# A change to a kernel

A Trainium2 kernel in raw Bass. Each change is traced through the code before it is run; then its result is given, and at the end why.

## The inputs

The reference program's inputs, by name, type and shape:

~~~text
L0_attn_hidden_states: float32 [2, 1024, 512]
L0_attn_Wq: float32 [384, 512]
L0_attn_Wk: float32 [384, 512]
L0_attn_Wv: float32 [384, 512]
L0_attn_Wo: float32 [512, 384]
L0_attn_Wb: float32 [6, 512]
L0_attn_Wa: float32 [6, 512]
L0_attn_Wg: float32 [384, 512]
L0_attn_conv_q: float32 [384, 4]
L0_attn_conv_k: float32 [384, 4]
L0_attn_conv_v: float32 [384, 4]
L0_attn_o_norm_w: float32 [64]
L0_attn_A_log: float32 [6]
L0_attn_dt_bias: float32 [6]
L0_ffn_gate_W_packed: int32 [4096, 256]
L0_ffn_gate_scales: float32 [4096, 16]
L0_ffn_up_W_packed: int32 [4096, 256]
L0_ffn_up_scales: float32 [4096, 16]
L0_ffn_down_W_packed: int32 [512, 2048]
L0_ffn_down_scales: float32 [512, 128]
L1_attn_wq_d: float32 [512, 64]
L1_attn_wkv_d: float32 [512, 64]
L1_attn_wq_u: float32 [64, 256]
L1_attn_wk_u: float32 [64, 256]
L1_attn_wv_u: float32 [64, 512]
L1_attn_wo: float32 [512, 512]
L1_ffn_w_gate: float32 [512, 2048]
L1_ffn_w_up: float32 [512, 2048]
L1_ffn_w_down: float32 [2048, 512]
~~~

## The kernel

This version passes the check below. Parts that the changes do not touch are left out, as marked.

~~~python
from contextlib import ExitStack
import numpy as np
import concourse.bass as bass
from concourse import mybir
F32 = mybir.dt.float32
F32R = mybir.dt.float32r
F16 = mybir.dt.float16
BF16 = mybir.dt.bfloat16
I32 = mybir.dt.int32
ALU = mybir.AluOpType
ACT = mybir.ActivationFunctionType
AX = mybir.AxisListType
P = 128
BATCH, SEQ, DIM = 2, 1024, 512
TOKENS = BATCH * SEQ
TILES = TOKENS // P
KT = DIM // P
TB = 512
# ... lines 19 to 32 left out
    def sb(self, name, shape, dt=F32):
        return self.stack.enter_context(self.nc.sbuf_tensor(f"{self.prefix}_{name}", shape, dt))
    def ps(self, name, shape, dt=F32):
        return self.stack.enter_context(self.nc.psum_tensor(f"{self.prefix}_{name}", shape, dt))
    def sem(self, name):
        self.sems.append(self.nc.alloc_semaphore(name=f"{self.prefix}_{name}"))
        return self.sems[-1]
    def block(self):
        return self.stack.enter_context(self.nc.Block())
def matmul3(pe, out, w_hi, w_lo, x_hi, x_lo, start, stop):
    pe.matmul(out, w_hi, x_hi, start=start, stop=False)
    pe.matmul(out, w_hi, x_lo, start=False, stop=False)
    return pe.matmul(out, w_lo, x_hi, start=False, stop=stop)
# ... lines 46 to 49 left out
def normalise(nc, prefix, stream, ident, feat_hi, feat_lo, feature_tiles):
    with Scope(nc, prefix) as s:
        raw = s.sb("raw_stats", [P, TILES, 6])
        mean, gap, var = (s.sb(x, [P, TILES]) for x in ("mean", "gap", "var"))
# ... lines 54 to 56 left out
        turned = [s.ps(f"turned{b}", [P, KT, P]) for b in range(2)]
# ... lines 58 to 69 left out
        def _(dve):
# ... lines 71 to 90 left out
            def low(i, b):
                dve.wait_ge(hi_done, i + 1)
                cols = bass.ts(i, P)
# ... lines 94 to 121 left out
def nvfp4_feed_forward(nc, stream, feat_hi, feat_lo, codes, scales):
    with Scope(nc, "fp4") as s:
# ... lines 124 to 130 left out
        hidden = s.sb("hidden", [P, 2, TB])
# ... lines 132 to 138 left out
        w_hi_done, w_lo_done = s.sem("w_hi_done"), s.sem("w_lo_done")
# ... lines 140 to 147 left out
        def _(sp):
            def load(group):
                sp.dma_start(words[:], codes[bass.ds(group, 1), :, :].rearrange("g p c -> (g p) c")).then_inc(loaded, 16)
                src = scales[bass.ds(group, 1), :, :]
                rows = bass.AP(tensor=src.tensor, offset=src.offset,
                               ap=[[FP4_COLS, P // 16], [0, 16], [1, FP4_COLS]])
                sp.dma_start(scale[:], rows).then_inc(loaded, 16)
# ... lines 155 to 176 left out
        def _(dve):
# ... lines 178 to 186 left out
            def add(n, tb):
# ... lines 188 to 191 left out
            def body(it, first, last):
                for t in range(STEPS):
                    n = STEPS * it + t
                    b, tb = t // BLOCKS, t % BLOCKS
                    for c in range(2):
                        chunk = 2 * n + c
# ... lines 198 to 202 left out
                    for c in range(2):
                        chunk = 2 * n + c
# ... lines 205 to 228 left out
        def _(act):
# ... lines 230 to 236 left out
            def body(it, last):
                for t in range(STEPS):
                    n = STEPS * it + t
                    b, tb = t // BLOCKS, t % BLOCKS
                    for c in range(2):
                        chunk = 2 * n + c
# ... lines 243 to 245 left out
                    for c in range(2):
                        chunk = 2 * n + c
# ... lines 248 to 258 left out
        def _(pe):
            pe.sem_inc(down_done, 2 * SUB)
            def gate_up(n, group, b, tb):
                pe.wait_ge(w_hi_done, 2 * group + 4)
                pe.wait_ge(w_lo_done, 2 * group + 4)
                cols = slice(tb * TB, (tb + 1) * TB)
                for c in range(2):
                    for part, ps in ((0, gate_ps[c]), (1, up_ps[c])):
# ... lines 267 to 274 left out
                        last.then_inc((gate_done, up_done)[part], 1)
            def down(n, b, t):
                pe.wait_ge(h_hi_done, 2 * n + 4)
                pe.wait_ge(h_lo_done, 2 * n + 4)
                for j in range(SUB):
                    pe.wait_ge(added, SUB * n + j + 1)
                    rows = slice(j * P, (j + 1) * P)
# ... lines 282 to 294 left out
            with pe.Fori(0, LOOPS - 1) as it:
                body(it, False)
            body(LOOPS - 1, True)
HEADS0, HEAD_DIM0, CONV = 6, 64, 4
KEY = HEADS0 * HEAD_DIM0
CT = KEY // P
CHUNK = P
CHUNKS = SEQ // CHUNK
BH = BATCH * HEADS0
LOGITS = 2 * HEADS0
GATE_COLS = KEY + LOGITS
LEVELS = 6
# ... lines 307 to 313 stand in the diff
def project_conv(nc, feat_hi, feat_lo, w_qkv, conv_w, qkv):
    with Scope(nc, "pc") as s:
        taps = s.sb("taps", [P, CT * 3 * CONV])
        w32 = [s.sb(f"w32_{q}", [P, KT * P]) for q in range(3)]
# ... lines 318 to 325 stand in the diff
        product_done, copied = s.sem("product_done"), s.sem("copied")
        taps_done, silu_done = s.sem("taps_done"), s.sem("silu_done")
        block = s.block()
# ... lines 329 to 339 stand in the diff
        @block.scalar
        def _(act):
            act.preload_act_table(ACT.Silu)
            act.sem_inc(copied, BLOCKS)
            def high_weights(tile, q):
                act.wait_ge(arrived_w[q], 16 * tile + 16)
                act.wait_ge(product_done, 4 * (3 * tile + q) + 4)
                act.copy(w_hi[q][:], w32[q][:]).then_inc(w_hi_done, 1)
            def body(tile, last):
                for q in range(3):
                    n = 3 * tile + q
                    if not (last and q == 2):
                        high_weights(tile + (q == 2), (q + 1) % 3)
                    act.wait_ge(taps_done, 4 * n + 4)
                    for blk in range(BLOCKS):
                        act.wait_ge(product_done, 4 * n + blk + 13)
                        b, half = divmod(blk, SEQ // TB)
# ... lines 357 to 364 stand in the diff
            body(CT - 1, True)
        @block.vector
        def _(dve):
            dve.sem_inc(taps_done, 4)
            dve.wait_ge(arrived, 16)
            dve.wait_ge(zeroed, 1)
            def low_weights(tile, q):
                dve.wait_ge(w_hi_done, 3 * tile + q + 1)
                dve.tensor_tensor(w_lo[q][:], w32[q][:], w_hi[q][:].bitcast(F32),
                                  ALU.subtract).then_inc(w_lo_done, 1)
            def body(tile, last):
                for q in range(3):
                    n = 3 * tile + q
# ... lines 378 to 384 stand in the diff
                        src = padded[:, :, i:i + SEQ]
                        if i == 0:
                            dve.tensor_scalar(row, src, tap, None, ALU.mult).then_inc(taps_done, 1)
                        else:
                            dve.wait_ge(taps_done, 4 * n + 4 + i)
                            dve.scalar_tensor_tensor(out=row, in0=src, scalar=tap, in1=row,
                                                     op0=ALU.mult, op1=ALU.add).then_inc(taps_done, 1)
            low_weights(0, 0)
            with dve.Fori(0, CT - 1) as tile:
                body(tile, False)
            body(CT - 1, True)
        @block.tensor
        def _(pe):
            pe.sem_inc(product_done, 12)
            with pe.Fori(0, CT) as tile:
                for q in range(3):
                    n = 3 * tile + q
                    pe.wait_ge(w_lo_done, n + 1)
                    for blk in range(BLOCKS):
                        pe.wait_ge(copied, 4 * n + blk + 1)
                        cols = slice(blk * TB, (blk + 1) * TB)
# ... lines 406 to 410 left out
def gates_and_decays(nc, feat_hi, feat_lo, w_gate, head_rows, gate, beta, decay):
    with Scope(nc, "gd") as s:
        w32 = s.sb("w32", [P, KT, GATE_COLS])
        w_hi, w_lo = s.sb("w_hi", [P, KT, GATE_COLS], F32R), s.sb("w_lo", [P, KT, GATE_COLS], F32R)
        rows = s.sb("rows", [P, KEY + 2 * HEADS0])
# ... lines 416 to 419 left out
        banks = [s.ps(f"bank{b}", [P, GATE_COLS]) for b in range(2)]
        arrived = s.sem("arrived")
        w_hi_done, w_lo_done = s.sem("w_hi_done"), s.sem("w_lo_done")
        tiled, product_done, silu_done, logits_done, weighted = (
            s.sem(x) for x in ("tiled", "product_done", "silu_done", "logits_done", "weighted"))
# ... lines 425 to 427 left out
        def _(sp):
            sp.dma_start(w32[:], w_gate.rearrange("k p n -> p k n")).then_inc(arrived, 16)
            sp.dma_start(rows[:], head_rows.partition_broadcast(P)).then_inc(arrived, 16)
        @block.gpsimd
        def _(pool):
            with pool.Fori(0, TILES // 2) as i:
                for b in range(2):
                    pool.wait_ge(product_done, 2 * i + b + 1)
                    cols = bass.ts(2 * i + b, P)
                    pool.tensor_copy(tile_hi[:, b], feat_hi[:, :, cols]).then_inc(tiled, 1)
                    pool.tensor_copy(tile_lo[:, b], feat_lo[:, :, cols]).then_inc(tiled, 1)
# ... lines 439 to 451 left out
        def _(act):
            act.preload_act_table(ACT.Silu)
            act.sem_inc(logits_done, 2)
            act.wait_ge(arrived, 32)
            act.copy(w_hi[:], w32[:]).then_inc(w_hi_done, 1)
            with act.Fori(0, TILES // 2) as i:
                for b in range(2):
                    act.wait_ge(product_done, 2 * i + b + 3)
                    at = bass.ds(2 * i + b, 1)
                    act.activation(gate[:, at, 0:KEY], banks[b][:, 0:KEY], ACT.Silu).then_inc(silu_done, 1)
                    act.copy(logits[:, at, :], banks[b][:, KEY:]).then_inc(logits_done, 1)
            act.preload_act_table_set("natural_log_exp_and_others")
            act.activation(rate[:], rows[:, KEY + HEADS0:], ACT.Exp).then_inc(act_step, 1)
# ... lines 465 to 471 left out
        def _(dve):
            dve.wait_ge(w_hi_done, 1)
            dve.tensor_tensor(w_lo[:], w32[:], w_hi[:].bitcast(F32), ALU.subtract).then_inc(w_lo_done, 1)
            norm_weight = rows[:, 0:KEY].rearrange("p (o n) -> p o n", o=1)
            with dve.Fori(0, TILES) as i:
                dve.wait_ge(silu_done, i + 1)
                row = gate[:, bass.ds(i, 1), 0:KEY]
                dve.tensor_tensor(row, row, norm_weight, ALU.mult).then_inc(weighted, 1)
# ... lines 480 to 482 left out
            dve.tensor_tensor(z, z, bias, ALU.add).then_inc(dve_step, 1)
# ... lines 484 to 487 left out
            dve.tensor_scalar(soft[:], soft[:], 1.0, None, ALU.add).then_inc(dve_step, 1)
            dve.tensor_scalar(beta[:], beta[:], 1.0, None, ALU.add).then_inc(dve_step, 1)
# ... lines 490 to 492 left out
            dve.scalar_tensor_tensor(out=soft[:], in0=z, scalar=0.0, in1=soft[:],
                                     op0=ALU.max, op1=ALU.add).then_inc(dve_step, 1)
            dve.wait_ge(dve_step, 6)
            spread = rate[:].rearrange("p (o h) -> p o h", o=1).broadcast_to([P, TILES, HEADS0])
            dve.tensor_tensor(decay[:], soft[:], spread, ALU.mult).then_inc(dve_step, 1)
            dve.wait_ge(dve_step, 7)
            dve.tensor_scalar(decay[:], decay[:], -1.0, None, ALU.mult).then_inc(dve_step, 1)
def delta_rule(nc, stream, ident, mask, hidden, qkv, beta, decay, w_out):
    with Scope(nc, "dr") as s:
# ... lines 502 to 515 stand in the diff
        w32 = g_cols[:].rearrange("p h t -> p (h t)").rearrange("p (k n) -> p k n", k=CT)
        e_g = s.sb("e_g", [P, 3, BH])
        minus_e_g = s.sb("minus_e_g", [P, BH])
# ... lines 519 to 535 stand in the diff
            s.sem(x) for x in ("y_ps", "z_ps", "w_ps", "u_ps", "o_ps", "state_ps", "o_turned", "out_ps"))
        e_g_done, squared, v_done, dec_done, fm_done, t0_done, w_done, o_squared, o_hi_done = (
            s.sem(x) for x in ("e_g_done", "squared", "v_done", "dec_done", "fm_done", "t0_done", "w_done",
                               "o_squared", "o_hi_done"))
        summed, normed, scaled, small, a_done, att_done, tt_done, y_done, t_done = (
            s.sem(x) for x in ("summed", "normed", "scaled", "small", "a_done", "att_done", "tt_done", "y_done", "t_done"))
        evens_done = s.sem("evens_done")
        u_done, state_done, o_summed, o_done, gated, o_lo_done, written = (
            s.sem(x) for x in ("u_done", "state_done", "o_summed", "o_done", "gated", "o_lo_done", "written"))
        block = s.block()
        def const(which, heads):
            return mask[:, which:which + 1, :].broadcast_to([P, heads, P])
        def fours(ap, f):
            return ap[:, 4 * f:4 * f + 4, :]
        def product_heads(ap, f):
            return ap[:, (slice(0, 8, 2), slice(1, 8, 2), slice(8, 12))[f], :]
        def bank_of_four(b):
            return banks[b][:].rearrange("p (h t) -> p h t", h=4)
        def bank_of_heads(b):
            return banks[b][:, 0:KEY].rearrange("p (h d) -> p h d", h=HEADS0)
        def heads(ap):
            if len(ap.shape) == 2:
                return ap.rearrange("p (h d) -> p h d", d=HEAD_DIM0)
            return ap.rearrange("p b (h d) -> p (b h) d", d=HEAD_DIM0)
        def along(ap, width):
            return ap.unsqueeze(2).broadcast_to([P, ap.shape[1], width])
        def tile_of(b, c):
            return bass.ds(b * CHUNKS + c, 1)
        def half_rows(h):
            return slice((h % 2) * HEAD_DIM0, (h % 2 + 1) * HEAD_DIM0)
# ... lines 566 to 576 stand in the diff
            pool.memset(state[:], 0.0).then_inc(const_done, 1)
            pool.wait_ge(const_done, 2)
            pool.wait_ge(w_lo_done, 1)
# ... lines 580 to 588 stand in the diff
                pool.wait_ge(now_done, 4 * c + 4)
                g_flat = g_now[:].rearrange("p b h -> p (b h)")
                beta_flat = beta_now[:].rearrange("p b h -> p (b h)")
                pool.tensor_tensor(g_cols[:], const(UPTO, BH), along(g_flat, P), ALU.mult).then_inc(g_cols_done, 1)
                pool.wait_ge(summed, 2 * c + 2)
                pool.tensor_tensor(norm[:], norm[:], power[:], ALU.pow).then_inc(norm_done, 1)
                pool.wait_ge(dec_done, 3 * c + 3)
                pool.tensor_tensor(a_t[:], att[:], const(BEFORE, BH), ALU.mult).then_inc(masked, 1)
# ... lines 597 to 602 stand in the diff
        @block.scalar
        def _(act):
            act.preload_act_table(ACT.Exp)
            act.wait_ge(arrived, 16)
            act.copy(w_hi[:], w32).then_inc(w_hi_done, 1)
            with act.Fori(0, CHUNKS) as c:
                for b in range(BATCH):
                    for part in range(2):
                        act.wait_ge(turned, 6 * c + 3 * b + part + 1)
                        act.activation(square[:, b, part, :], banks[3 * b + part][:, 0:KEY],
                                       ACT.Square).then_inc(squared, 1)
                    act.wait_ge(turned, 6 * c + 3 * b + 3)
                    act.copy(v_t[:, b, :], banks[3 * b + 2][:, 0:KEY]).then_inc(v_done, 1)
                act.wait_ge(sums_done, c + 1)
                act.activation(e_g[:], banks[6][:, 0:3 * BH], ACT.Exp).then_inc(e_g_done, 1)
                for f in range(FOURS):
                    act.wait_ge(dlog_done, 3 * c + f + 1)
                    act.activation(fours(att, f), bank_of_four(7 - f % 2), ACT.Exp).then_inc(dec_done, 1)
                for x in range(6):
                    act.wait_ge(fm_turned, 6 * c + x + 1)
                    act.copy(fm[:, x // 2, x % 2], banks[x][:, 0:KEY].rearrange("p (k t) -> p k t", k=CT))\
                       .then_inc(fm_done, 1)
# ... lines 625 to 630 stand in the diff
                       .then_inc(w_done, 1)
                for odd in range(2):
                    act.wait_ge(o_ps, 2 * c + odd + 1)
                    act.activation(o_square[:, odd, :], banks[2 + odd][:, 0:KEY], ACT.Square).then_inc(o_squared, 1)
                for b in range(BATCH):
                    act.wait_ge(o_turned, 2 * c + b + 1)
                    act.copy(o_hi[:, b], banks[5 + b][:, 0:KEY].rearrange("p (k t) -> p k t", k=CT))\
                       .then_inc(o_hi_done, 1)
        @block.vector
        def _(dve):
            dve.wait_ge(w_hi_done, 1)
            dve.tensor_tensor(w_lo[:], w32, w_hi[:].bitcast(F32), ALU.subtract).then_inc(w_lo_done, 1)
            dve.sem_inc(written, 2)
            dve.sem_inc(state_done, 2)
            with dve.Fori(0, CHUNKS) as c:
                dve.wait_ge(squared, 4 * c + 4)
                dve.tensor_reduce(norm[:].rearrange("p b a h -> p (b a h)"),
                                  square.rearrange("p b a (h d) -> p (b a h) d", d=HEAD_DIM0),
                                  AX.X, ALU.add).then_inc(summed, 1)
                dve.wait_ge(summed, 2 * c + 1)
                dve.tensor_scalar(norm[:], norm[:], 1e-6, None, ALU.add).then_inc(summed, 1)
                dve.wait_ge(norm_done, c + 1)
                dve.tensor_scalar(norm[:, :, 0, :], norm[:, :, 0, :], HEAD_DIM0 ** -0.5, None,
                                  ALU.mult).then_inc(small, 1)
                dve.wait_ge(e_g_done, c + 1)
                dve.tensor_scalar(minus_e_g[:], e_g[:, 0, :], -1.0, None, ALU.mult).then_inc(small, 1)
                dve.tensor_copy(e_end[0:HEAD_DIM0, :], e_g[0:HEAD_DIM0, 2, 0::2]).then_inc(small, 1)
                dve.tensor_copy(e_end[HEAD_DIM0:, :], e_g[HEAD_DIM0:, 2, 1::2]).then_inc(small, 1)
                dve.wait_ge(small, 4 * c + 4)
                for b in range(BATCH):
                    dve.tensor_tensor(heads(k_n[:, b, :]), bank_of_heads(3 * b + 1),
                                      along(norm[:, b, 1, :], HEAD_DIM0), ALU.mult).then_inc(normed, 1)
                    dve.tensor_tensor(heads(q_n[:, b, :]), bank_of_heads(3 * b),
# ... lines 664 to 670 stand in the diff
                    dve.wait_ge(kk_done, 3 * c + f + 1)
                    dve.tensor_tensor(product_heads(a_t, f), bank_of_four(f), product_heads(a_t, f), ALU.mult).then_inc(a_done, 1)
# ... lines 673 to 698 stand in the diff
                    dve.tensor_tensor(u_m[:, odd::2, :], bank_of_heads(odd),
                                      along(beta_flat[:, odd::2], HEAD_DIM0), ALU.mult).then_inc(u_done, 1)
                for odd in range(2):
                    dve.wait_ge(o_squared, 2 * c + odd + 1)
                dve.tensor_reduce(o_norm[:], heads(o_square[:]), AX.X, ALU.add).then_inc(o_summed, 1)
                dve.wait_ge(o_summed, 2 * c + 1)
                dve.tensor_scalar(o_norm[:], o_norm[:], 1.0 / HEAD_DIM0, EPS, ALU.mult, ALU.add).then_inc(o_summed, 1)
                dve.wait_ge(state_ps, c + 1)
                dve.tensor_tensor(state[:], state[:], along(e_end[:], HEAD_DIM0), ALU.mult).then_inc(state_done, 1)
                dve.wait_ge(state_done, 2 * c + 3)
                dve.tensor_tensor(state[:], state[:], banks[4][:, 0:KEY].rearrange("p (j d) -> p j d", j=PAIRS),
                                  ALU.add).then_inc(state_done, 1)
                dve.wait_ge(o_norm_done, c + 1)
                for odd in range(2):
                    dve.tensor_tensor(heads(o_n[:])[:, odd::2, :], bank_of_heads(2 + odd),
                                      along(o_norm[:, HEADS0 * odd:HEADS0 * (odd + 1)], HEAD_DIM0),
                                      ALU.mult).then_inc(o_done, 1)
                dve.wait_ge(o_done, 2 * c + 2)
                for b in range(BATCH):
                    row = o_n[:, b:b + 1, :]
                    dve.tensor_tensor(row, row, stream[:, tile_of(b, c), 0:KEY], ALU.mult).then_inc(gated, 1)
                for b in range(BATCH):
                    dve.wait_ge(o_hi_done, 2 * c + b + 1)
                    dve.tensor_tensor(o_lo[:, b], banks[5 + b][:, 0:KEY].rearrange("p (k t) -> p k t", k=CT),
                                      o_hi[:, b].bitcast(F32), ALU.subtract).then_inc(o_lo_done, 1)
                dve.wait_ge(residual_in, 32 * c + 32)
                for b in range(BATCH):
                    dve.wait_ge(out_ps, 2 * c + b + 1)
                    row = stream[:, tile_of(b, c), :]
                    bank = banks[(7, 0)[b]][:].rearrange("p (o n) -> p o n", o=1)
                    dve.tensor_tensor(row, row, bank, ALU.add).then_inc(written, 1)
        @block.tensor
# ... lines 731 to 742 stand in the diff
                for x, which in enumerate((UPTO, AFTER, ONES)):
                    last = pe.matmul(banks[6][:, BH * x:BH * (x + 1)], mask[:, which, :], g, start=True, stop=True)
                last.then_inc(sums_done, 1)
                pe.wait_ge(g_cols_done, c + 1)
                for f in range(FOURS):
                    if f == 1:
# ... lines 749 to 751 left out
                    pe.matmul(banks[7 - f % 2][:], mask[:, AFTER, :], fours(g_cols, f).rearrange("p h t -> p (h t)"),
                              start=True, stop=True).then_inc(dlog_done, 1)
                pe.wait_ge(v_done, 2 * c + 2)
                for x, (source, done, count) in enumerate((
                        (k_n, normed, 4 * c + 4), (k_n, normed, 4 * c + 4), (q_n, normed, 4 * c + 4),
                        (q_n, normed, 4 * c + 4), (q_g, scaled, 3 * c + 1), (q_g, scaled, 3 * c + 1))):
# ... lines 758 to 761 left out
                for kind, done in ((0, kk_done), (1, qk_done)):
                    pe.wait_ge(fm_done, 6 * c + 6)
                    for i in (0, 1, 2, 3, 4, 5, 6, 7, 8, 10, 9, 11):
                        b, h = divmod(i, HEADS0)
                        bank, col = (i % 2, i // 2) if i < 8 else (2, i - 8)
                        if i == 9:
                            pe.wait_ge(evens_done, 2 * c + kind + 1)
                        last = pe.matmul(banks[3 * kind + bank][:, col * P:(col + 1) * P],
                                         fm[half_rows(h), 0, b, h // 2, :], fm[half_rows(h), kind, b, h // 2, :],
                                         start=True, stop=True)
                        if i in (6, 7, 11):
                            last.then_inc(done, 1)
                        if i == 10:
                            last.then_inc(evens_done, 1)
# ... lines 776 to 818 stand in the diff
                    if i >= BH - 2:
                        last.then_inc(u_ps, 1)
                for i in range(BH):
                    b, h = divmod(i, HEADS0)
                    at = slice((i // 2) * HEAD_DIM0, (i // 2 + 1) * HEAD_DIM0)
                    pe.wait_ge(u_done, 2 * c + 2)
                    pe.matmul(banks[2 + i % 2][:, at], fm[half_rows(h), 2, b, h // 2, :], state[half_rows(h), i // 2, :],
                              start=True, stop=False)
                    last = pe.matmul(banks[2 + i % 2][:, at], att[:, i, :], u_m[:, i, :], start=False, stop=True)
                    if i >= BH - 2:
                        last.then_inc(o_ps, 1)
                for i in range(BH):
                    b, h = divmod(i, HEADS0)
                    last = pe.matmul(banks[4][half_rows(h), (i // 2) * HEAD_DIM0:(i // 2 + 1) * HEAD_DIM0],
                                     k_d[:, b, h * HEAD_DIM0:(h + 1) * HEAD_DIM0], u_m[:, i, :], start=True, stop=True)
                last.then_inc(state_ps, 1)
                for b in range(BATCH):
                    pe.wait_ge(gated, 2 * c + b + 1)
                    for k in range(CT):
                        last = pe.transpose(banks[5 + b][:, k * P:(k + 1) * P], o_n[:, b, k * P:(k + 1) * P], ident[:])
                    last.then_inc(o_turned, 1)
                for b in range(BATCH):
                    pe.wait_ge(o_lo_done, 2 * c + b + 1)
                    for k in range(CT):
# ... lines 843 to 851 stand in the diff
            normalise(nc, "n0a", stream, ident, feat_hi, feat_lo, feature_tiles_plain)
            project_conv(nc, feat_hi, feat_lo, w_qkv, conv_w, qkv)
            gates_and_decays(nc, feat_hi, feat_lo, w_gate, head_rows, stream, beta, decay)
        delta_rule(nc, stream, ident, mask, hidden, qkv, beta, decay, w_out)
HEADS1, HALF, HEAD_DIM1, LATENT = 16, 16, 32, 64
QUAD = 4
QUADS = HEADS1 // QUAD
QTILES = SEQ // P
STACK = 4 * HALF
def latents(nc, feat_hi, feat_lo, w_down, w_value, lat_hi, lat_lo, values):
    with Scope(nc, "lat") as s:
# ... lines 863 to 869 left out
        w_hi_done, w_lo_done = s.sem("w_hi_done"), s.sem("w_lo_done")
# ... lines 871 to 883 left out
        def _(act):
            act.wait_ge(arrived, 32)
            act.copy(wd_hi[:], wd32[:]).then_inc(w_hi_done, 1)
            act.copy(wv_hi[KV, :], wv32[KV, :]).then_inc(w_hi_done, 1)
            for b in range(BLOCKS):
                act.wait_ge(lat_done, b + 1)
                act.copy(lat_hi[:, b * TB:(b + 1) * TB], lat_ps[b % 2][:]).then_inc(hi_done, 1)
# ... lines 891 to 895 left out
        def _(dve):
            dve.wait_ge(w_hi_done, 2)
            dve.tensor_tensor(wd_lo[:], wd32[:], wd_hi[:].bitcast(F32), ALU.subtract).then_inc(w_lo_done, 1)
            dve.tensor_tensor(wv_lo[KV, :], wv32[KV, :], wv_hi[KV, :].bitcast(F32),
                              ALU.subtract).then_inc(w_lo_done, 1)
            for b in range(BLOCKS):
                dve.wait_ge(hi_done, b + 1)
                cols = slice(b * TB, (b + 1) * TB)
# ... lines 904 to 910 left out
        def _(pe):
            pe.wait_ge(w_hi_done, 2)
            pe.wait_ge(w_lo_done, 2)
            for b in range(BLOCKS):
                if b >= 2:
                    pe.wait_ge(lo_done, b - 1)
                cols = slice(b * TB, (b + 1) * TB)
# ... lines 918 to 921 left out
            for i in range(TILES):
# ... lines 923 to 926 left out
                cols = slice(i * P, (i + 1) * P)
                matmul3(pe, val_ps[i % 2][:], lat_hi[KV, cols], lat_lo[KV, cols], wv_hi[KV, :], wv_lo[KV, :],
                        True, True).then_inc(val_done, 1)
def rotated_heads(nc, lat_hi, lat_lo, w_up, cos_sin, rotated):
    with Scope(nc, "rot") as s:
# ... lines 932 to 934 left out
        part = s.sb("part", [P, 2, SEQ])
# ... lines 936 to 941 left out
        stored = [s.sem(f"stored{x}") for x in range(2)]
# ... lines 943 to 960 left out
        def _(pe):
            pe.sem_inc(proj_done, 4)
            pe.wait_ge(wu_lo_done, 1)
            def body(n, b, quad):
                for x in range(2):
                    pe.wait_ge(part_done, 2 * n + x + 1)
                    bank = product[2 * (quad % 2) + x]
                    for half in range(2):
                        cols = bass.ds(b * SEQ + half * TB, TB)
# ... lines 970 to 1008 left out
def softmax_heads(nc, ident, values, rotated, mixed):
    with Scope(nc, "att") as s:
# ... lines 1011 to 1021 left out
        turned = s.ps("turned", [P, 2, TB])
        loaded = [s.sem(f"loaded{j}") for j in range(QUAD)]
        ones_done = s.sem("ones_done")
        a_done, max_done, top_turned, top_done = (s.sem(x) for x in ("a_done", "max_done", "top_turned", "top_done"))
# ... lines 1026 to 1030 left out
        T = QTILES
# ... lines 1032 to 1038 left out
        def _(sp):
            for n in range(PASSES):
                for j in range(QUAD):
                    if n:
                        sp.wait_ge(b_done, T * (QUAD * (n - 1) + j + 1))
                    for first, dst, which, copies in ((0, q_stack[j], 0, 0), (0, q_stack[j], 1, 0),
# ... lines 1045 to 1047 left out
                        rows = slice(which * STACK // 2, (which + 1) * STACK // 2)
# ... lines 1049 to 1107 left out
        def _(dve):
            ones = probs[:, 0, :]
# ... lines 1110 to 1253 left out
def project_out(nc, prefix, stream, ident, mixed, w_out, width):
    kts = width // P
    with Scope(nc, prefix) as s:
        w32 = s.sb("w32", [P, kts, DIM])
# ... lines 1258 to 1260 left out
        turned = [s.ps(f"turned{b}", [P, kts, P]) for b in range(2)]
        out_ps = [s.ps(f"out{b}", [P, DIM]) for b in range(2)]
        arrived, w_hi_done, w_lo_done = s.sem("arrived"), s.sem("w_hi_done"), s.sem("w_lo_done")
# ... lines 1264 to 1339 left out
def sparse_feed_forward(nc, stream, feat_hi, feat_lo, weights):
    with Scope(nc, "sp") as s:
# ... lines 1342 to 1346 left out
        hidden = s.sb("hidden", [P, 4, TB])
# ... lines 1348 to 1356 left out
        w_hi_done, w_lo_done = s.sem("w_hi_done"), s.sem("w_lo_done")
        gate_done, up_done = s.sem("gate_done"), s.sem("up_done")
        silu_done, product_done, size_done = s.sem("silu_done"), s.sem("product_done"), s.sem("size_done")
# ... lines 1360 to 1364 left out
        def _(sp):
            def load(group, part, slot):
                sp.dma_start(staged[slot][:], weights[bass.ds(group, 1), part, :, :]
                             .rearrange("g p c -> (g p) c")).then_inc(arrived[part], 16)
# ... lines 1369 to 1380 left out
        def _(dve):
# ... lines 1382 to 1388 left out
            def add(n, tb):
# ... lines 1390 to 1470 left out
        def _(pe):
            pe.sem_inc(down_done, SUB)
            def gate_up(n, g, tb):
                pe.wait_ge(w_hi_done, 3 * g + 2)
                pe.wait_ge(w_lo_done, 3 * g + 2)
                cols = slice(tb * TB, (tb + 1) * TB)
# ... lines 1477 to 1487 left out
            def down(n, g, tb):
# ... lines 1489 to 1491 left out
                for j in range(SUB):
                    pe.wait_ge(added, SUB * n + j + 1)
                    rows = slice(j * P, (j + 1) * P)
# ... lines 1495 to 1510 left out
def four_sublayers(nc, hidden, ident_in, masks_in, w_qkv, conv_w, w_gate, head_rows, w_out0, codes, scales,
                   w_down1, w_value1, w_up1, cos_sin, w_out1, w_sparse, out):
    with Scope(nc, "k") as s:
        stream = s.sb("stream", [P, TILES, DIM])
        ident = s.sb("ident", [P, P])
        arrived, stored = s.sem("arrived"), s.sem("stored")
# ... lines 1517 to 1549 left out
def delta_layout(x):
# ... lines 1551 to 1554 left out
    return (w.transpose(1, 0, 4, 3, 2).reshape(CT, 3, P, KT * P), conv.transpose(2, 1, 0, 3).reshape(P, CT, 3 * CONV),
            gate.reshape(KT, P, GATE_COLS),
            np.concatenate([np.tile(x["L0_attn_o_norm_w"], HEADS0), x["L0_attn_dt_bias"], x["L0_attn_A_log"]]),
            x["L0_attn_Wo"].T)
def nvfp4_layout(x):
    def rows(a):
# ... lines 1561 to 1572 left out
        at = slice(side * LATENT, (side + 1) * LATENT)
        for which, cols in enumerate((w, w[..., swapped])):
# ... lines 1575 to 1582 left out
def kernel(**inputs):
# ... lines 1584 to 1586 left out
    w_qkv, conv_w, w_gate, head_rows, w_out0 = delta_layout(x)
# ... lines 1588 to 1605 left out
~~~

## The check

Each version is built for the chip and then run in the instruction-level simulator with its race detector on. The run must end, and the outputs must be finite and agree with the reference within bounds. A version can fail by a data race, a semaphore race, a deadlock, NaN or inf, wrong values, a read of memory that it has not written, or a refusal by the build. The simulator fills memory that was never written with NaN and refuses most reads of bytes that still belong to an earlier tile.

## Change 1, to the kernel above

~~~diff
--- before.py
+++ after.py
@@ -307,7 +307,7 @@
 def masks():
     r, c = np.arange(P)[:, None], np.arange(P)[None, :]
     below = [-((r // n % 2 == 1) & (c // n == r // n - 1)).astype(np.float32) for n in (1, 2, 4, 8, 16, 32, 64)]
-    out = [r <= c, r > c, np.ones((P, P)), r < c, below[0].T] + below[1:]
+    out = [r <= c, r > c, np.ones((P, P)), r < c] + [m.T for m in below]
     return np.ascontiguousarray(np.stack([np.asarray(m, np.float32) for m in out], 1))
 UPTO, AFTER, ONES, BEFORE, PAIR_T, LEVEL0 = range(6)
 N_MASKS = LEVEL0 + LEVELS
@@ -318,8 +318,10 @@
         w_hi = [s.sb(f"w_hi{q}", [P, KT * P], F32R) for q in range(3)]
         w_lo = [s.sb(f"w_lo{q}", [P, KT * P], F32R) for q in range(3)]
         padded = s.sb("padded", [P, BATCH, CONV - 1 + SEQ])
+        rows = [s.sb(f"rows{q}", [P, BATCH, SEQ]) for q in range(3)]
         banks = [s.ps(f"bank{b}", [P, TB]) for b in range(BLOCKS)]
         arrived_w = [s.sem(f"arrived_w{q}") for q in range(3)]
+        stored = [s.sem(f"stored{q}") for q in range(3)]
         arrived = s.sem("arrived")
         zeroed = s.sem("zeroed")
         w_hi_done, w_lo_done = s.sem("w_hi_done"), s.sem("w_lo_done")
@@ -329,11 +331,18 @@
         @block.sync
         def _(sp):
             sp.dma_start(taps[:], conv_w.rearrange("p i t -> p (i t)")).then_inc(arrived, 16)
-            for tile in range(CT):
-                for q in range(3):
-                    if tile:
-                        sp.wait_ge(w_lo_done, 3 * (tile - 1) + q + 1)
-                    sp.dma_start(w32[q][:], w_qkv[tile, q]).then_inc(arrived_w[q], 16)
+            for q in range(3):
+                sp.sem_inc(stored[q], 16)
+                sp.dma_start(w32[q][:], w_qkv[0, q]).then_inc(arrived_w[q], 16)
+            for n in range(3 * CT):
+                tile, q = divmod(n, 3)
+                sp.wait_ge(silu_done, n + 1)
+                sp.dma_start(qkv[CT * q + tile], rows[q][:].rearrange("p b t -> p (b t)")).then_inc(stored[q], 16)
+                if tile < CT - 1:
+                    sp.wait_ge(w_lo_done, n + 1)
+                    sp.dma_start(w32[q][:], w_qkv[tile + 1, q]).then_inc(arrived_w[q], 16)
+            for q in range(3):
+                sp.wait_ge(stored[q], 16 * CT + 16)
         @block.gpsimd
         def _(pool):
             pool.memset(padded[:, :, 0:CONV - 1], 0.0).then_inc(zeroed, 1)
@@ -357,8 +366,7 @@
                         at = CONV - 1 + half * TB
                         act.copy(padded[:, b, at:at + TB], banks[blk][:]).then_inc(copied, 1)
                     act.wait_ge(taps_done, 4 * n + 8)
-                    row = qkv[:, bass.ds(3 * q + tile, 1), :]
-                    act.activation(row, row, ACT.Silu).then_inc(silu_done, 1)
+                    act.activation(rows[q][:], rows[q][:], ACT.Silu).then_inc(silu_done, 1)
             high_weights(0, 0)
             with act.Fori(0, CT - 1) as tile:
                 body(tile, False)
@@ -378,7 +386,8 @@
                     if not (last and q == 2):
                         low_weights(tile + (q == 2), (q + 1) % 3)
                     dve.wait_ge(copied, 4 * n + 8)
-                    row = qkv[:, bass.ds(3 * q + tile, 1), :].rearrange("p o (b t) -> p (o b) t", b=BATCH)
+                    dve.wait_ge(stored[q], 16 * tile + 16)
+                    row = rows[q][:]
                     for i in range(CONV):
                         at = 3 * CONV * tile + CONV * q + i
                         tap = taps[:, bass.ds(at, 1)]
@@ -502,14 +511,14 @@
         FOURS = BH // 4
         PAIRS = BH // 2
         w_hi, w_lo = s.sb("w_hi", [P, CT, DIM], F32R), s.sb("w_lo", [P, CT, DIM], F32R)
-        raw = s.sb("raw", [P, BATCH, 3 * CT, P])
+        raw = [s.sb(f"raw{u}", [P, BATCH, 3 * CT, P]) for u in range(2)]
         norm, power = (s.sb(x, [P, BATCH, 2, HEADS0]) for x in ("norm", "power"))
         q_n, k_n, k_d, v_t = (s.sb(x, [P, BATCH, KEY]) for x in ("q_n", "k_n", "k_d", "v_t"))
         o_n = q_n
         o_hi, o_lo = s.sb("o_hi", [P, BATCH, CT, P], F32R), s.sb("o_lo", [P, BATCH, CT, P], F32R)
         q_g = s.sb("q_g", [P, BATCH, KEY])
         o_square = q_g
-        k_w = raw[:].rearrange("p b i t -> p (b i t)")[:, 0:BATCH * KEY].rearrange("p (b n) -> p b n", b=BATCH)
+        k_w = s.sb("k_w", [P, BATCH, KEY])
         fm = s.sb("fm", [P, 3, BATCH, CT, P])
         g_now, beta_now = s.sb("g_now", [P, BATCH, HEADS0]), s.sb("beta_now", [P, BATCH, HEADS0])
         g_cols = s.sb("g_cols", [P, BH, P])
@@ -519,17 +528,23 @@
         e_end = s.sb("e_end", [P, PAIRS])
         att = s.sb("att", [P, BH, P])
         a_t = s.sb("a_t", [P, BH, P])
-        t_m, t_t, y_m = (s.sb(x, [P, BH, P]) for x in ("t_m", "t_t", "y_m"))
-        square = y_m[:].rearrange("p h t -> p (h t)").rearrange("p (b a n) -> p b a n", b=BATCH, a=2)
+        a_l = s.sb("a_l", [P, 2, BH, P], F32R)
+        t_m, t_t, y_m = (s.sb(x, [P, BH, P], F32R) for x in ("t_m", "t_t", "y_m"))
+        gap = s.sb("gap", [P, BH, P])
+        t_f = s.sb("t_f", [P, BH, P])
+        square = s.sb("square", [P, BATCH, 2, KEY])
         w_t = s.sb("w_t", [P, PAIRS, P])
         u_m = s.sb("u_m", [P, BH, HEAD_DIM0])
         state = s.sb("state", [P, PAIRS, HEAD_DIM0])
         o_norm = s.sb("o_norm", [P, BH])
         banks = [s.ps(f"bank{b}", [P, TB]) for b in range(8)]
         arrived, residual_in = s.sem("arrived"), s.sem("residual_in")
+        raw_in = [s.sem(f"raw_in{u}") for u in range(2)]
+        a_l_done, gap_done, residue_ps, residue_done, refined_ps, refined = (
+            s.sem(x) for x in ("a_l_done", "gap_done", "residue_ps", "residue_done", "refined_ps", "refined"))
         w_hi_done, w_lo_done, const_done = s.sem("w_hi_done"), s.sem("w_lo_done"), s.sem("const_done")
-        raw_done, now_done, g_cols_done, norm_done, masked, beta_in, o_norm_done = (
-            s.sem(x) for x in ("raw_done", "now_done", "g_cols_done", "norm_done", "masked", "beta_in", "o_norm_done"))
+        now_done, g_cols_done, norm_done, masked, beta_in, o_norm_done = (
+            s.sem(x) for x in ("now_done", "g_cols_done", "norm_done", "masked", "beta_in", "o_norm_done"))
         turned, sums_done, dlog_done, fm_turned, kk_done, qk_done, t0_turned = (
             s.sem(x) for x in ("turned", "sums_done", "dlog_done", "fm_turned", "kk_done", "qk_done", "t0_turned"))
         y_ps, z_ps, w_ps, u_ps, o_ps, state_ps, o_turned, out_ps = (
@@ -566,11 +581,20 @@
         @block.sync
         def _(sp):
             sp.dma_start(w32, w_out.rearrange("(k p) n -> p k n", p=P)).then_inc(arrived, 16)
-            with sp.Fori(0, CHUNKS) as c:
+            def load(c):
+                for b in range(BATCH):
+                    cols = slice(b * SEQ + c * CHUNK, b * SEQ + (c + 1) * CHUNK)
+                    sp.dma_start(raw[c % 2][:, b], qkv[:, :, cols].rearrange("i p t -> p i t")).then_inc(raw_in[c % 2], 16)
+            load(0)
+            for c in range(CHUNKS):
+                if c + 1 < CHUNKS:
+                    if c:
+                        sp.wait_ge(turned, 6 * c)
+                    load(c + 1)
                 for b in range(BATCH):
                     sp.wait_ge(gated, 2 * c + b + 1)
-                    rows = hidden[bass.ds((b * CHUNKS + c) * P, P), :]
-                    sp.dma_start(stream[:, tile_of(b, c), :], rows).then_inc(residual_in, 16)
+                    rows = hidden[(b * CHUNKS + c) * P:(b * CHUNKS + c + 1) * P, :]
+                    sp.dma_start(stream[:, b * CHUNKS + c, :], rows).then_inc(residual_in, 16)
         @block.gpsimd
         def _(pool):
             pool.memset(power[:], -0.5).then_inc(const_done, 1)
@@ -580,9 +604,6 @@
             with pool.Fori(0, CHUNKS) as c:
                 pool.wait_ge(written, 2 * c + 2)
                 pool.wait_ge(state_done, 2 * c + 2)
-                for b in range(BATCH):
-                    cols = bass.ds(b * SEQ + c * CHUNK, CHUNK)
-                    pool.tensor_copy(raw[:, b], qkv[:, :, cols]).then_inc(raw_done, 1)
                 for b in range(BATCH):
                     pool.tensor_copy(g_now[:, b, :], decay[:, tile_of(b, c), :]).then_inc(now_done, 1)
                     pool.tensor_copy(beta_now[:, b, :], beta[:, tile_of(b, c), :]).then_inc(now_done, 1)
@@ -597,6 +618,14 @@
                 pool.wait_ge(masked, 2 * c + 1)
                 pool.tensor_tensor(a_t[:], a_t[:], along(beta_flat, P), ALU.mult).then_inc(beta_in, 1)
                 pool.tensor_tensor(att[:], att[:], const(UPTO, BH), ALU.mult).then_inc(masked, 1)
+                pool.wait_ge(a_done, 3 * c + 3)
+                for level in range(LEVELS):
+                    if level >= 2:
+                        pool.wait_ge(y_ps, FOURS * (LEVELS * c + level - 1))
+                    pool.tensor_tensor(a_l[:, level % 2], a_t[:], const(LEVEL0 + level, BH), ALU.mult).then_inc(a_l_done, 1)
+                pool.wait_ge(t_done, 2 * FOURS * LEVELS * (c + 1))
+                pool.tensor_tensor(gap[:], ident[:].unsqueeze(1).broadcast_to([P, BH, P]), t_m[:].bitcast(F32),
+                                   ALU.subtract).then_inc(gap_done, 1)
                 pool.wait_ge(o_summed, 2 * c + 2)
                 pool.tensor_tensor(o_norm[:], o_norm[:], power[:].rearrange("p b a h -> p (b a h)")[:, 0:BH],
                                    ALU.pow).then_inc(o_norm_done, 1)
@@ -625,6 +654,11 @@
                 for f in range(FOURS):
                     act.wait_ge(t0_turned, 3 * c + f + 1)
                     act.copy(fours(t_m, f), bank_of_four(f)).then_inc(t0_done, 1)
+                for level in range(LEVELS):
+                    for f in range(FOURS):
+                        at = FOURS * (LEVELS * c + level) + f
+                        act.wait_ge(y_ps, at + 1)
+                        act.copy(fours(y_m, f), bank_of_four(f)).then_inc(y_done, 1)
                 for b in range(BATCH):
                     act.wait_ge(w_ps, 2 * c + b + 1)
                     act.copy(w_t[:, CT * b:CT * b + CT, :], banks[6 + b][:, 0:KEY].rearrange("p (k t) -> p k t", k=CT))\
@@ -664,7 +698,7 @@
                                       along(norm[:, b, 0, :], HEAD_DIM0), ALU.mult).then_inc(normed, 1)
                 dve.wait_ge(normed, 4 * c + 4)
                 dve.tensor_tensor(heads(q_g[:]), heads(q_n[:]), along(e_g[:, 0, :], HEAD_DIM0), ALU.mult).then_inc(scaled, 1)
-                dve.tensor_tensor(heads(k_w), heads(k_n[:]), along(minus_e_g[:], HEAD_DIM0), ALU.mult).then_inc(scaled, 1)
+                dve.tensor_tensor(heads(k_w[:]), heads(k_n[:]), along(minus_e_g[:], HEAD_DIM0), ALU.mult).then_inc(scaled, 1)
                 dve.tensor_tensor(heads(k_d[:]), heads(k_n[:]), along(e_g[:, 1, :], HEAD_DIM0), ALU.mult).then_inc(scaled, 1)
                 dve.wait_ge(beta_in, c + 1)
                 for f in range(FOURS):
@@ -673,26 +707,29 @@
                 dve.wait_ge(a_done, 3 * c + 3)
                 dve.tensor_tensor(t_t[:], a_t[:], const(PAIR_T, BH), ALU.mult).then_inc(tt_done, 1)
                 dve.wait_ge(tt_done, 2 * c + 1)
-                dve.tensor_tensor(t_t[:], t_t[:], ident[:].unsqueeze(1).broadcast_to([P, BH, P]), ALU.add).then_inc(tt_done, 1)
+                dve.tensor_tensor(t_t[:], t_t[:].bitcast(F32), ident[:].unsqueeze(1).broadcast_to([P, BH, P]), ALU.add).then_inc(tt_done, 1)
                 dve.wait_ge(masked, 2 * c + 2)
                 for f in range(FOURS):
                     dve.wait_ge(qk_done, 3 * c + f + 1)
                     dve.tensor_tensor(product_heads(att, f), bank_of_four(3 + f), product_heads(att, f), ALU.mult).then_inc(att_done, 1)
                 dve.wait_ge(t0_done, 3 * c + 3)
                 for level in range(LEVELS):
-                    last = level == LEVELS - 1
-                    for f in range(FOURS):
-                        at = FOURS * (LEVELS * c + level) + f
-                        dve.wait_ge(y_ps, at + 1)
-                        dve.tensor_tensor(fours(y_m, f), bank_of_four(f), const(LEVEL0 + level, 4),
-                                          ALU.mult).then_inc(y_done, 1)
                     for f in range(FOURS):
                         at = FOURS * (LEVELS * c + level) + f
                         dve.wait_ge(z_ps, at + 1)
-                        if not last:
-                            dve.tensor_tensor(fours(t_m, f), fours(t_m, f), bank_of_four(3 + f),
-                                              ALU.add).then_inc(t_done, 1)
-                        dve.tensor_tensor(fours(t_t, f), fours(t_t, f), bank_of_four(f), ALU.add).then_inc(t_done, 1)
+                        dve.tensor_tensor(fours(t_m, f), fours(t_m, f).bitcast(F32), bank_of_four(3 + f),
+                                          ALU.add).then_inc(t_done, 1)
+                        dve.tensor_tensor(fours(t_t, f), fours(t_t, f).bitcast(F32), bank_of_four(f),
+                                          ALU.add).then_inc(t_done, 1)
+                dve.wait_ge(gap_done, c + 1)
+                for f in range(FOURS):
+                    dve.wait_ge(residue_ps, 3 * c + f + 1)
+                    dve.tensor_tensor(fours(y_m, f), fours(gap, f), bank_of_four(3 + f),
+                                      ALU.subtract).then_inc(residue_done, 1)
+                for f in range(FOURS):
+                    dve.wait_ge(refined_ps, 3 * c + f + 1)
+                    dve.tensor_tensor(fours(t_f, f), fours(t_t, f).bitcast(F32), bank_of_four(f),
+                                      ALU.add).then_inc(refined, 1)
                 beta_flat = beta_now[:].rearrange("p b h -> p (b h)")
                 for odd in range(2):
                     dve.wait_ge(u_ps, 2 * c + odd + 1)
@@ -731,12 +768,12 @@
         def _(pe):
             pe.wait_ge(w_lo_done, 1)
             pe.wait_ge(const_done, 2)
-            with pe.Fori(0, CHUNKS) as c:
+            def chunk(c, pair, u):
                 for b in range(BATCH):
-                    pe.wait_ge(raw_done, 2 * c + b + 1)
+                    pe.wait_ge(raw_in[u], 32 * (pair + 1))
                     for part in range(3):
                         for k in range(CT):
-                            last = pe.transpose(banks[3 * b + part][:, k * P:(k + 1) * P], raw[:, b, CT * part + k, :], ident[:])
+                            last = pe.transpose(banks[3 * b + part][:, k * P:(k + 1) * P], raw[u][:, b, CT * part + k, :], ident[:])
                         last.then_inc(turned, 1)
                 pe.wait_ge(now_done, 4 * c + 4)
                 g = g_now[:].rearrange("p b h -> p (b h)")
@@ -776,43 +813,55 @@
                 pe.wait_ge(tt_done, 2 * c + 2)
                 for f in range(FOURS):
                     for j in range(4):
-                        last = pe.transpose(banks[f][:, j * P:(j + 1) * P], t_t[:, 4 * f + j, :], ident[:])
+                        last = pe.transpose(banks[f][:, j * P:(j + 1) * P], t_t[:, 4 * f + j, :].bitcast(F32), ident[:])
                     last.then_inc(t0_turned, 1)
                 for level in range(LEVELS):
-                    updates = 2 * FOURS * LEVELS - FOURS
+                    pe.wait_ge(a_l_done, LEVELS * c + level + 1)
                     for f in range(FOURS):
                         if level == 0:
                             pe.wait_ge(t0_done, 3 * c + f + 1)
                             pe.wait_ge(att_done, 3 * c + 3)
                         else:
-                            pe.wait_ge(t_done, updates * c + 2 * (FOURS * (level - 1) + f) + 2)
+                            pe.wait_ge(t_done, 2 * (FOURS * (LEVELS * c + level - 1) + f) + 2)
                         for j in range(4):
-                            i = 4 * f + j
-                            last = pe.matmul(banks[f][:, j * P:(j + 1) * P], a_t[:, i, :], t_m[:, i, :],
+                            x = 4 * f + j
+                            last = pe.matmul(banks[f][:, j * P:(j + 1) * P], a_l[:, level % 2, x, :], t_m[:, x, :],
                                              start=True, stop=True)
                         last.then_inc(y_ps, 1)
                     for f in range(FOURS):
                         pe.wait_ge(y_done, FOURS * (LEVELS * c + level) + f + 1)
                         for j in range(4):
-                            i = 4 * f + j
+                            x = 4 * f + j
                             cols = slice(j * P, (j + 1) * P)
-                            if level < LEVELS - 1:
-                                pe.matmul(banks[3 + f][:, cols], t_t[:, i, :], y_m[:, i, :], start=True, stop=True)
-                            last = pe.matmul(banks[f][:, cols], y_m[:, i, :], t_t[:, i, :], start=True, stop=True)
+                            pe.matmul(banks[3 + f][:, cols], t_t[:, x, :], y_m[:, x, :], start=True, stop=True)
+                            last = pe.matmul(banks[f][:, cols], y_m[:, x, :], t_t[:, x, :], start=True, stop=True)
                         last.then_inc(z_ps, 1)
-                pe.wait_ge(t_done, updates * (c + 1))
+                pe.wait_ge(t_done, 2 * FOURS * LEVELS * (c + 1))
+                for f in range(FOURS):
+                    for j in range(4):
+                        x = 4 * f + j
+                        last = pe.matmul(banks[3 + f][:, j * P:(j + 1) * P], a_t[:, x, :], t_m[:, x, :].bitcast(F32),
+                                         start=True, stop=True)
+                    last.then_inc(residue_ps, 1)
+                for f in range(FOURS):
+                    pe.wait_ge(residue_done, 3 * c + f + 1)
+                    for j in range(4):
+                        x = 4 * f + j
+                        last = pe.matmul(banks[f][:, j * P:(j + 1) * P], y_m[:, x, :], t_t[:, x, :], start=True, stop=True)
+                    last.then_inc(refined_ps, 1)
+                pe.wait_ge(refined, 3 * c + 3)
                 pe.wait_ge(scaled, 3 * c + 3)
                 for i in range(BH):
                     b, h = divmod(i, HEADS0)
                     last = pe.matmul(banks[6 + b][half_rows(h), (h // 2) * P:(h // 2 + 1) * P],
-                                     k_w[:, b, h * HEAD_DIM0:(h + 1) * HEAD_DIM0], t_t[:, i, :], start=True, stop=True)
+                                     k_w[:, b, h * HEAD_DIM0:(h + 1) * HEAD_DIM0], t_f[:, i, :], start=True, stop=True)
                     if h == HEADS0 - 1:
                         last.then_inc(w_ps, 1)
                 pe.wait_ge(w_done, 2 * c + 2)
                 for i in range(BH):
                     b, h = divmod(i, HEADS0)
                     at = slice((i // 2) * HEAD_DIM0, (i // 2 + 1) * HEAD_DIM0)
-                    pe.matmul(banks[i % 2][:, at], t_t[:, i, :], v_t[:, b, h * HEAD_DIM0:(h + 1) * HEAD_DIM0],
+                    pe.matmul(banks[i % 2][:, at], t_f[:, i, :], v_t[:, b, h * HEAD_DIM0:(h + 1) * HEAD_DIM0],
                               start=True, stop=False)
                     last = pe.matmul(banks[i % 2][:, at], w_t[half_rows(h), i // 2, :], state[half_rows(h), i // 2, :],
                                      start=False, stop=True)
@@ -843,9 +892,12 @@
                         last = matmul3(pe, banks[(7, 0)[b]][:], o_hi[:, b, k, :], o_lo[:, b, k, :],
                                        w_hi[:, k, :], w_lo[:, k, :], k == 0, k == CT - 1)
                     last.then_inc(out_ps, 1)
+            with pe.Fori(0, CHUNKS // 2) as pair:
+                for u in range(2):
+                    chunk(2 * pair + u, pair, u)
 def delta_attention(nc, stream, ident, mask, hidden, w_qkv, conv_w, w_gate, head_rows, w_out):
     with Scope(nc, "da") as keep:
-        qkv = keep.sb("qkv", [P, 3 * CT, TOKENS])
+        qkv = nc.dram_tensor("qkv", (3 * CT, P, TOKENS), F32).ap()
         beta, decay = keep.sb("beta", [P, TILES, HEADS0]), keep.sb("decay", [P, TILES, HEADS0])
         with Scope(nc, "daf") as f:
             feat_hi, feat_lo = f.sb("feat_hi", [P, KT, TOKENS], F32R), f.sb("feat_lo", [P, KT, TOKENS], F32R)
~~~

### Trace

1. Hunks, in order.
   - `masks()`: all seven `below` masks are now transposed; the count stays 4+7 = 11.
   - `project_conv`: new SBUF `rows[q]` and semaphores `stored[q]`. SP now stores rows to `qkv` and interleaves the weight loads. Silu and the taps work on `rows[q]`.
   - `delta_rule` buffers: `raw` is doubled, `k_w` and `square` get their own memory, and `a_l`, `gap`, `t_f` are new. `t_m`, `t_t`, `y_m` become F32R. New semaphores appear, and `raw_done` goes.
   - SP block: unrolled, with `load(c)` by DMA.
   - Pool: the raw copies are removed, `a_l` and `gap` are added.
   - ACT: copies `y_m`.
   - DVE: new z additions, residue, refined sum.
   - PE: becomes `chunk(c, pair, u)`, waits on `raw_in[u]`, and adds residue and refined matmuls.
   - `delta_attention`: `qkv` becomes a DRAM tensor.

2. Masks. PE computes `a_l.T @ t_m`, and `a_l = a_t * const(LEVEL0 + level)` with `a_t` holding the transposed matrix. The mask must therefore be transposed too, and it now is. PAIR_T at index 4 is still `below[0].T`; levels occupy 5 to 10. Values agree.

3. Does `stored` count correctly? It starts at 16. DVE waits `16 * tile + 16`: tile 0 needs 16, tile 1 needs 32 (the store of tile 0), tile 2 needs 48. SP's last wait is 16*3+16 = 64 = 16+48. Each `stored[q]` has one store in flight, because the next write of `rows[q]` waits for it. The Trainium skill (DMA: Bandwidth & Descriptors) advises a semaphore at 0 at first DMA use, and `sp.sem_inc(stored[q], 16)` departs from that. In counting terms each wait is still met by one set of increments only. This leaves a small doubt.

4. Can SP's order in `project_conv` deadlock? Load (tile 1, q=0) is issued at n=0 after `silu_done` 1 and `w_lo_done` 1. ACT asks for it at n=2, after Silu 0. Middle: (tile 2, q=0) is issued at n=3 and wanted at n=5. At n=6..8 there are no loads. `w32[q]` is overwritten only after `w_lo_done` n+1, which itself follows `w_hi_done`, so both readers are finished. No cycle.

5. The DRAM path: `qkv[CT * q + tile]` is [128, 2048] and `rows[q]` flattened is [128, 2048]. All nine stores are covered by SP's final waits, and the same SP queue issues the later loads. The read in `load(c)` gives [128, 9, 128], matching `raw[u][:, b]`. Every element is written before it is read.

6. Does the double buffer of `raw` hold? `load(0)` and `load(1)` need nothing. At c=1, `sp.wait_ge(turned, 6)` lets `load(2)` into `raw[0]` after chunk 0's six groups. At c=6, `turned` 36 covers chunk 5, the previous user of `raw[1]`. PE waits `raw_in[u] >= 32 * (pair + 1)`, the full sum of both DMAs, so shared in-flight increments cannot mislead it. The buffers themselves are safe.

7. Space in `delta_rule`: roughly 140 KB of local buffers plus about 40 KB for stream, ident, mask, beta and decay. That is well below 208 KiB.

8. The inner levels. `a_l[:, level % 2]` at level 2 waits `y_ps` 3*(6c+1), the end of level 0; level 5 waits 3*(6c+4), the end of level 3. PE waits `a_l_done` 6c+level+1. Y products in bank f are copied by ACT before `y_done` lets PE rewrite bank f. DVE adds from banks 3+f and f, and `t_done` at level 1, f=0 is 2*(3*(6c))+2 = 36c+2, the two adds of group 0 at level 0. All 36 adds are awaited before the residue. Counts match.

9. Residue: pool writes `gap` after `t_done` 36(c+1), DVE waits `gap_done`, subtracts bank 3+f, and PE waits `residue_done` before using `y_m` and writing bank f. DVE's reads of bank f were covered by `t_done`. `refined` 3c+3 precedes the use of `t_f`. Operand dtypes pair up: F32R with F32R, and `t_m[:, x, :].bitcast(F32)` with the F32 `a_t`. Nothing here is out of order.

10. Next, the removed pool copies and the waits attached to them. The old chain was: `pool.wait_ge(written, 2 * c + 2)`, then `tensor_copy(raw...)`, then `raw_done`, then PE's transposes. So PE could not begin chunk c until DVE had finished the two `written` additions of chunk c-1. The new chain for PE is only `pe.wait_ge(raw_in[u], 32 * (pair + 1))`. Which banks did the old chain protect?
    - Chunk start writes `banks[3 * b + part]`, that is banks 0 to 5.
    - Banks 2, 3 and 4: DVE reads them before `gated`, and PE waited `gated` in the previous chunk. Ordered.
    - Bank 5: the `o_hi`/`o_lo` readers are covered by PE's `o_lo_done` wait. Ordered.
    - Banks 6 and 7: `sums` waits `now_done` and `dlog` waits `g_cols_done`. Pool produces both after its `written` wait. Ordered.
    - Bank 1: read for `u_m`, and `u_done` was awaited. Ordered.
    - Bank 0: `bank = banks[(7, 0)[b]]` is DVE's source for b=1 in the final addition. This reader finishes only with `written`.

11. Does anything else order bank 0? The end of chunk 0 on PE is `matmul3(pe, banks[(7, 0)[b]][:], ...)` and `last.then_inc(out_ps, 1)`, with no wait behind it. The next PE work is chunk 1: `raw_in[1] >= 32`. SP issued `load(1)` at c=0 with no wait at all, so that value is reached early. PE then transposes b=0, part=0 into `banks[0]`. DVE meanwhile waits `out_ps` 1, adds bank 7, waits `out_ps` 2, and reads all of bank 0. For chunk 2, `load(2)` waits only `turned` 6, also long before DVE's last addition of chunk 1. No semaphore connects the read to the write, on any trip from chunk 1 onward.

12. Is the overlap real as well as formal? PE reaches the transposes directly after raising `out_ps` to 2, which is the event that releases DVE's read. Both touch bank 0 on all 128 partitions. The Trainium skill (PSUM — Partial Sum Buffer) says a TensorE write and a VectorE access to one bank and quadrant at the same time are not arbitrated and raise an error.

13. Remaining places, briefly: `square` in its own buffer is rewritten by ACT after `turned` of the new chunk, which follows PE's `gated` wait and so DVE's reduction. `v_t`, `k_w` and `q_n` are read by PE before that point too. The loss is confined to bank 0.

14. Weighing. Project convolution, the DRAM transfer and the F32R levels hold by count. The DMA semaphore preset is a weak doubt. The unordered bank 0 pair is present on every schedule, first between chunk 0's output addition and chunk 1's first transpose, and precedes any comparison of outputs. The forecast is a data race on PSUM bank 0 between the PE transpose and the DVE read.

Verdict before the run: it fails with a data race (chance of passing: 4 in 100).

### Result

The version failed with a data race.

~~~text
PsumBankConflict: PSUM bank conflict (core 0): DVE READ(dr_bank0) and the earlier PE WRITE(dr_bank0) both use PSUM bank 0, partitions 0-31, and nothing orders them: the earlier instruction is PE instruction #1105 and engine DVE is only synchronized with PE instructions through #1102.
Prior Instruction I-2352 :  PE Matmult out=[dt.float32@dr_bank0_set+256:[[512, 128], [1, 128]]] in=[dt.float32@k_ident_set:[[128, 128], [1, 128]], dt.float32@dr_raw1_set+256:[[2304, 128], [1, 128]]] start_tensor_calc=True stop_tensor_calc=True is_transpose=True tile_size=(128, 128) tile_position=(0, 0)  update:S[dr_turned]++1
Current Instruction I-1687 : DVE TensorTensor wait:S[dr_out_ps]>=R[DVE_tmp_1503] out=[dt.float32@k_stream_set:R[DVE_tmp_1673][[8192, 128], [1, 512]]] in=[dt.float32@k_stream_set:R[DVE_tmp_1673][[8192, 128], [1, 512]], dt.float32@dr_bank0_set:[[512, 128], [1, 512]]] op=AluOpType.add  update:S[dr_written]++1
~~~

## Trying a fix

Steps 10 and 11 found this. DVE's `I-1687`, released by `dr_out_ps`, reads `dr_bank0`. PE's #1105 (`I-2352`) is the third transpose from `dr_raw1`, three after #1102. PE must again wait for `written` before `chunk` reuses bank 0, as the removed `raw_done` chain ensured.

~~~diff
--- before.py
+++ after.py
@@ -770,4 +770,5 @@
             pe.wait_ge(const_done, 2)
             def chunk(c, pair, u):
+                pe.wait_ge(written, 2 * c + 2)
                 for b in range(BATCH):
                     pe.wait_ge(raw_in[u], 32 * (pair + 1))
~~~

DVE presets `written` to 2 and adds 2 per chunk, so `2 * c + 2` passes at chunk 0 and afterwards requires both final additions of chunk c-1, bank 0 included. Those additions need only `out_ps` and residual loads of that chunk, none of which wait for chunk c, so no cycle arises. Both raw buffers and the DMA loads stay. The added risk is small; a fault in the F32R levels or later values that this race hid remains possible. Chance of passing: 89 in 100.

The patched version passed the check.

The run confirms that `pe.wait_ge(written, 2 * c + 2)` removes the conflict and that no second fault shows in the check; it was not run on a chip. The patch cures the fault. It gives up the overlap of chunk c's transposes with chunk c-1's additions and keeps the DMA prefetch.

## Why change 1 failed

The deciding rule is that a PE write and a DVE read of one PSUM bank and quadrant need an order. It is in the message and in the Trainium skill's PSUM page. In the passing kernel, `pool.wait_ge(written, 2 * c + 2)` stood before the raw copies, and PE waited on `raw_done`. That page reports a hardware error and mostly wrong reads when the two overlap in time, so a chip is exposed to the fault too (not run).

The trace in hindsight. The forecast was right. Steps 10 and 11 decided it: they asked what the removed pool copies had ordered, checked banks 0 to 7, and found bank 0 without a link. One detail of step 11 is false: `load(2)` does not wait only for `turned` 6, because SP has first passed `sp.wait_ge(gated, 2 * c + b + 1)` for both b of chunk 0. Those waits also come before DVE's additions of chunk 1, so the step's conclusion stands. Recounted: `stored` ends at 16 + 48 = 64; `turned` 36 covers chunks 0 to 5; `t_done` at level 1, f=0 is 36c+2.

Step 3's weak doubt about `sp.sem_inc(stored[q], 16)` is answered for the check only: the patched version keeps that line and passes.

To carry over. When a copy on another engine is replaced by a DMA prefetch, list the waits that stood before the copy and, for each PSUM bank or SBUF buffer written behind those waits, find what still orders its last accesses in the previous trip.
